# A block of dummy matmuls on the tensor engine before the attention prologue, with its own SBUF operand and semaphore

A Trainium2 kernel in raw Bass, reviewed for correctness before it was run.

## The reference

~~~python
import numpy as np
import jax
import jax.numpy as jnp
def _softmax(x, axis=-1):
    return jax.nn.softmax(x, axis=axis)
def _gelu(x):
    return jax.nn.gelu(x, approximate=True)
def _silu(x):
    return jax.nn.silu(x)
def _sigmoid(x):
    return jax.nn.sigmoid(x)
def _layernorm(x, axis=-1, eps=1e-05):
    m = jnp.mean(x, axis=axis, keepdims=True)
    v = jnp.var(x, axis=axis, keepdims=True)
    return (x - m) / jnp.sqrt(v + eps)
def _scatter_add(tgt, idx, src, axis=0):
    return tgt.at[idx].add(src)
def _segment_sum(src, seg, n):
    return jax.ops.segment_sum(src, seg, n)
kernel_name = 'mk_xattn_seq_d2_seqx_r8_9a1179'
def setup_inputs(seed: int=0):
    np.random.seed(seed)
    _w = jnp.asarray
    def _rec_inputs():
        import jax
        import jax.numpy as jnp
        _rk = jax.random.key(seed)
        x = -0.0003929 + 0.9999 * jax.random.normal(jax.random.fold_in(_rk, 1), (4, 256, 256), jnp.float32)
        _lenS = 256 - jax.random.randint(jax.random.fold_in(_rk, 7), (4,), 0, max(1, 256 // 4) + 1, jnp.int32)
        _lenS2 = 1601 - jax.random.randint(jax.random.fold_in(_rk, 8), (4,), 0, max(1, 1601 // 4) + 1, jnp.int32)
        _ctx_1024P = jax.random.normal(jax.random.fold_in(_rk, 11), (4, 16, 128), jnp.float32)
        _ctx_1024c = jax.random.dirichlet(jax.random.fold_in(_rk, 511), 0.3 * jnp.ones((16,), jnp.float32), (4, 1601))
        _ctx_1024t = jnp.einsum('bsk,bkd->bsd', _ctx_1024c, _ctx_1024P)
        _ctx_1024t = _ctx_1024t * jax.lax.rsqrt(jnp.mean(jnp.square(_ctx_1024t)) + 1e-12) * 0.953939
        ctx_1024 = 0.00191187 + 0.999416 * (_ctx_1024t + 0.3 * jax.random.normal(jax.random.fold_in(_rk, 611), (4, 1601, 128), jnp.float32))
        _validS = jnp.arange(256)[None, :] < _lenS[:, None]
        _validS2 = jnp.arange(1601)[None, :] < _lenS2[:, None]
        _causal = jnp.tril(jnp.ones((256, 256), dtype=bool))
        mask_BxS2_bk0 = jnp.logical_not(jnp.broadcast_to(_validS2[:, :], (4, 1601)))
        return (x, ctx_1024, mask_BxS2_bk0)
    x, ctx_1024, mask_BxS2_bk0 = _rec_inputs()
    def _L0_xattn_setup():
        import jax, jax.numpy as jnp
        import numpy as np
        DIM = 256
        DIM_MEDIA = 128
        HEADS = 16
        DIM_HEAD = 64
        INNER = HEADS * DIM_HEAD
        FF_INNER = 4 * DIM
        B, N_TOK, N_LAT = (4, 256, 64)
        EPS = 1e-05
        def layernorm(x, g, b):
            mu = jnp.mean(x, axis=-1, keepdims=True)
            var = jnp.var(x, axis=-1, keepdims=True)
            return (x - mu) * jax.lax.rsqrt(var + EPS) * g + b
        key = jax.random.key(seed)
        ks = jax.random.split(key, 12)
        x = jax.random.normal(ks[0], (B, N_TOK, DIM), dtype=jnp.float32)
        media = jax.random.normal(ks[1], (B, N_LAT, DIM_MEDIA), dtype=jnp.float32)
        media_mask = jax.random.randint(ks[2], (B, N_LAT), 0, 2).astype(bool)
        media_mask = media_mask.at[:, 0].set(True)
        s = lambda d: 1.0 / np.sqrt(d)
        Wq = jax.random.normal(ks[3], (DIM, INNER), dtype=jnp.float32) * s(DIM)
        Wkv = jax.random.normal(ks[4], (DIM_MEDIA, 2 * INNER), dtype=jnp.float32) * s(DIM_MEDIA)
        Wo = jax.random.normal(ks[5], (INNER, DIM), dtype=jnp.float32) * s(INNER)
        W1 = jax.random.normal(ks[6], (DIM, FF_INNER), dtype=jnp.float32) * s(DIM)
        W2 = jax.random.normal(ks[7], (FF_INNER, DIM), dtype=jnp.float32) * s(FF_INNER)
        return {'x': x, 'media': media, 'media_mask': media_mask, 'ln_q_g': jnp.ones((DIM,), jnp.float32), 'ln_q_b': jnp.zeros((DIM,), jnp.float32), 'Wq': Wq, 'Wkv': Wkv, 'Wo': Wo, 'attn_gate': jax.random.normal(ks[8], (1,), jnp.float32) * 0.5, 'ln_ff_g': jnp.ones((DIM,), jnp.float32), 'ln_ff_b': jnp.zeros((DIM,), jnp.float32), 'W1': W1, 'W2': W2, 'ff_gate': jax.random.normal(ks[9], (1,), jnp.float32) * 0.5}
    _L0_xattn_all = _L0_xattn_setup()
    _L0_xattn_in = {k: v for k, v in _L0_xattn_all.items() if k in ('ln_q_g', 'ln_q_b', 'Wq', 'Wkv', 'Wo', 'attn_gate', 'ln_ff_g', 'ln_ff_b', 'W1', 'W2', 'ff_gate')}
    del _L0_xattn_all
    def _L1_xattn_setup():
        import jax, jax.numpy as jnp
        import numpy as np
        EPS = 1e-06
        def _rmsnorm(x, w):
            var = jnp.mean(jnp.square(x), axis=-1, keepdims=True)
            return x * jax.lax.rsqrt(var + EPS) * w
        key = jax.random.key(seed)
        ks = jax.random.split(key, 6)
        B, N, M = (4, 512, 256)
        d_model, memory_dim = (256, 128)
        hidden_states = jax.random.normal(ks[0], (B, N, d_model), dtype=jnp.float32)
        memory = jax.random.normal(ks[1], (B, M, memory_dim), dtype=jnp.float32)
        W_mem = jax.random.normal(ks[2], (d_model, memory_dim), dtype=jnp.float32) / np.sqrt(memory_dim)
        W_gate = jax.random.normal(ks[3], (d_model, 2 * d_model), dtype=jnp.float32) / np.sqrt(2 * d_model)
        b_gate = jax.random.normal(ks[4], (d_model,), dtype=jnp.float32) * 0.01
        norm_w = jnp.ones((d_model,), dtype=jnp.float32)
        return {'hidden_states': hidden_states, 'memory': memory, 'W_mem': W_mem, 'W_gate': W_gate, 'b_gate': b_gate, 'norm_w': norm_w}
    _L1_xattn_all = _L1_xattn_setup()
    _L1_xattn_in = {k: v for k, v in _L1_xattn_all.items() if k in ('W_mem', 'W_gate', 'b_gate', 'norm_w')}
    del _L1_xattn_all
    return {'x': x, 'ctx_1024': ctx_1024, 'mask_BxS2_bk0': mask_BxS2_bk0, 'L0_xattn_ln_q_g': _L0_xattn_in['ln_q_g'], 'L0_xattn_ln_q_b': _L0_xattn_in['ln_q_b'], 'L0_xattn_Wq': _L0_xattn_in['Wq'], 'L0_xattn_Wkv': _L0_xattn_in['Wkv'], 'L0_xattn_Wo': _L0_xattn_in['Wo'], 'L0_xattn_attn_gate': _L0_xattn_in['attn_gate'], 'L0_xattn_ln_ff_g': _L0_xattn_in['ln_ff_g'], 'L0_xattn_ln_ff_b': _L0_xattn_in['ln_ff_b'], 'L0_xattn_W1': _L0_xattn_in['W1'], 'L0_xattn_W2': _L0_xattn_in['W2'], 'L0_xattn_ff_gate': _L0_xattn_in['ff_gate'], 'L1_xattn_W_mem': _L1_xattn_in['W_mem'], 'L1_xattn_W_gate': _L1_xattn_in['W_gate'], 'L1_xattn_b_gate': _L1_xattn_in['b_gate'], 'L1_xattn_norm_w': _L1_xattn_in['norm_w']}
def reference(x, ctx_1024, mask_BxS2_bk0, L0_xattn_ln_q_g, L0_xattn_ln_q_b, L0_xattn_Wq, L0_xattn_Wkv, L0_xattn_Wo, L0_xattn_attn_gate, L0_xattn_ln_ff_g, L0_xattn_ln_ff_b, L0_xattn_W1, L0_xattn_W2, L0_xattn_ff_gate, L1_xattn_W_mem, L1_xattn_W_gate, L1_xattn_b_gate, L1_xattn_norm_w):
    import jax
    import jax.numpy as jnp
    def _L0_xattn_ref(x, media, media_mask, ln_q_g, ln_q_b, Wq, Wkv, Wo, attn_gate, ln_ff_g, ln_ff_b, W1, W2, ff_gate):
        import jax, jax.numpy as jnp
        import numpy as np
        DIM = 256
        DIM_MEDIA = 128
        HEADS = 16
        DIM_HEAD = 64
        INNER = HEADS * DIM_HEAD
        FF_INNER = 4 * DIM
        B, N_TOK, N_LAT = (4, 256, 64)
        EPS = 1e-05
        def layernorm(x, g, b):
            mu = jnp.mean(x, axis=-1, keepdims=True)
            var = jnp.var(x, axis=-1, keepdims=True)
            return (x - mu) * jax.lax.rsqrt(var + EPS) * g + b
        scale = DIM_HEAD ** (-0.5)
        qn = layernorm(x, ln_q_g, ln_q_b)
        q = qn @ Wq * scale
        kv = media @ Wkv
        k, v = jnp.split(kv, 2, axis=-1)
        split_heads = lambda t: t.reshape(t.shape[0], t.shape[1], HEADS, DIM_HEAD).transpose(0, 2, 1, 3)
        q, k, v = (split_heads(q), split_heads(k), split_heads(v))
        sim = jnp.einsum('bhid,bhjd->bhij', q, k)
        neg_inf = jnp.finfo(sim.dtype).min
        sim = jnp.where(media_mask[:, None, None, :], sim, neg_inf)
        attn = jax.nn.softmax(sim, axis=-1)
        out = jnp.einsum('bhij,bhjd->bhid', attn, v)
        out = out.transpose(0, 2, 1, 3).reshape(x.shape[0], x.shape[1], INNER)
        attn_out = out @ Wo
        x = x + jnp.tanh(attn_gate) * attn_out
        h = layernorm(x, ln_ff_g, ln_ff_b)
        h = jax.nn.gelu(h @ W1, approximate=False) @ W2
        x = x + jnp.tanh(ff_gate) * h
        return x
    def _L1_xattn_ref(hidden_states, memory, W_mem, W_gate, b_gate, norm_w):
        import jax, jax.numpy as jnp
        import numpy as np
        EPS = 1e-06
        def _rmsnorm(x, w):
            var = jnp.mean(jnp.square(x), axis=-1, keepdims=True)
            return x * jax.lax.rsqrt(var + EPS) * w
        D = hidden_states.shape[-1]
        memory_proj = jnp.einsum('bme,de->bmd', memory, W_mem)
        scores = jnp.einsum('bnd,bmd->bnm', hidden_states, memory_proj) / jnp.sqrt(jnp.float32(D))
        attn = jax.nn.softmax(scores, axis=-1)
        memory_context = jnp.einsum('bnm,bmd->bnd', attn, memory_proj)
        gate_input = jnp.concatenate([hidden_states, memory_context], axis=-1)
        gate = jax.nn.sigmoid(jnp.einsum('bnf,df->bnd', gate_input, W_gate) + b_gate)
        fused = hidden_states + gate * memory_context
        return _rmsnorm(fused, norm_w)
    x = _L0_xattn_ref(x, ctx_1024, mask_BxS2_bk0, L0_xattn_ln_q_g, L0_xattn_ln_q_b, L0_xattn_Wq, L0_xattn_Wkv, L0_xattn_Wo, L0_xattn_attn_gate, L0_xattn_ln_ff_g, L0_xattn_ln_ff_b, L0_xattn_W1, L0_xattn_W2, L0_xattn_ff_gate)
    x = _L1_xattn_ref(x, ctx_1024, L1_xattn_W_mem, L1_xattn_W_gate, L1_xattn_b_gate, L1_xattn_norm_w)
    return x
_drawn_inputs = setup_inputs
def setup_inputs(seed=0):
    import zlib
    import numpy as np
    out = dict(_drawn_inputs(seed))
    spreads = {'L0_xattn_ln_q_g': (1.0, 0.6),
     'L0_xattn_ln_q_b': (0.0, 0.8),
     'L0_xattn_ln_ff_g': (1.0, 0.6),
     'L0_xattn_ln_ff_b': (0.0, 2.0),
     'L1_xattn_norm_w': (1.0, 0.2)}
    factors = {'L1_xattn_b_gate': 52.029}
    for name, (base, spread) in spreads.items():
        noise = np.random.default_rng([zlib.crc32(name.encode()), seed]).standard_normal(out[name].shape)
        drawn = base * np.exp(spread * noise) if base else spread * noise
        out[name] = jnp.asarray(drawn.astype(out[name].dtype))
    for name, factor in factors.items():
        out[name] = (out[name] * factor).astype(out[name].dtype)
    return out
~~~

## The kernel before

This version passed the check below.

Parts that the change does not touch are left out, as marked.

~~~python
import concourse.bass as bass
from concourse import mybir
from contextlib import ExitStack
F32 = mybir.dt.float32
F32R = mybir.dt.float32r
U8 = mybir.dt.uint8
ACT = mybir.ActivationFunctionType
ALU = mybir.AluOpType
AX = mybir.AxisListType
P = 128
BIG = 2.0 ** 100
LAG = 3
SPLIT_AT = 2
RECIPROCAL_PARTS = 4
FIRST_TURN = """S0 Q0 A10 S1 K0 A11 Q1 A12 S2 V0 P0 D L0 S3 A0 M0.0.0 M0.1.0 S4 K1 E0 L1 S5 K2 A1 E1 A2 E2 A3 L2 M0.0.1
                E3 K3 F L3 A4 M1.0.0 A5 S6 V1 S7 M1.1.0 O0.0 S8 M0.1.1 M0.0.3 A6 P1 M0.0.2 M0.1.2 M0.1.3 S9 S10 M1.0.2
                V2 A7 M1.1.2 O0.1 M1.0.1 S11 M1.0.3 M1.1.1 M1.1.3 N A8 O1.0 V3 S12 A9 R O1.1 H""".split()
ODD_TURN = """S0 Q0 K0 A10 S1 P0 Q1 L0 K1 S2 M0.0.0 A11 S3 A12 L1 M0.1.0 K2 D M1.0.0 S4 S5 L2 A0 K3 A1 E0 V4 E1 L3 A2
              A3 M0.0.1 S6 M0.0.2 M0.1.1 M0.0.3 M0.1.3 S7 M0.1.2 S8 M1.1.0 A4 M1.0.1 A5 V5 M1.1.1 M1.0.3 M1.0.2 S9 A6
              M1.1.2 M1.1.3 E2 E3 S10 V6 S11 A7 A8 N R F S12 A9 P1""".split()
EVEN_TURN = """S0 Q0 Q1 K0 K1 S1 K2 L0 P0 A10 L1 L2 A11 A12 S2 M0.0.0 A0 D E0 E1 V0 S3 V1 V2 M0.1.0 M0.0.1 M1.0.0 S4 K3
               A1 P1 M0.0.2 L3 S5 S6 M0.1.1 M0.1.2 A2 S7 M1.0.1 M1.0.2 M0.0.3 A3 M1.1.1 M0.1.3 S8 S9 M1.1.2 M1.1.0 A4
               A5 E2 E3 M1.0.3 V3 A6 M1.1.3 A7 S10 S11 A8 F N R A9 S12""".split()
LAST_BUT_ONE_TURN = """S0 A10 X K0 S1 A11 Q0 Q1 K1 B L0 K2 A12 L1 A0 L2 S2 S3 M0.0.0 D M0.1.0 Y A1 K3 A2 M0.0.1 L3 S4 S5 A3
                       M0.0.3 M0.0.2 S6 M0.1.3 M1.0.0 M0.1.2 S7 S8 M1.0.2 M1.1.0 A4 S9 M0.1.1 M1.0.1 M1.1.1 S10 S11 P0 M1.0.3
                       A5 M1.1.2 M1.1.3 S12 N A6 E0 P1 E1 E2 E3 A7 A8 R F A9 Z""".split()
LAST_TURN = """S0 T0 U0 T1 T2 S1 W0 W1 U1 T3 U2 A10 A11 A12 S2 U3 T4 C U4 A0 G0 I K0 K1 Q0 D Q1 S3 L0 G1 L1 V0 M0.0.0
               M0.1.0 A1 M0.0.1 E0 S4 K2 M1.0.0 L2 S5 P0 A2 E1 A3 K3 L3 G2 M0.1.1 G3 M0.0.3 M0.0.2 V1 E2 S6 M1.1.0 S7
               M0.1.3 A4 E3 S8 V2 M1.0.1 M1.1.1 A5 M0.1.2 S9 M1.0.3 V3 M1.0.2 S10 M1.1.2 M1.1.3 A6 A7 S11 V4 N F V5 P1
               R V6 A8 S12 A9""".split()
def attention_order(pairs, tiles):
    turns = {0: FIRST_TURN, pairs - 2: LAST_BUT_ONE_TURN, pairs - 1: LAST_TURN}
    order = []
    for j in range(pairs):
        ahead_before, before = (0, j - 1) if j else (-1, pairs - 1)
        ahead_next, following = (0, j + 1) if j + 1 < pairs else (1, 0)
        for word in turns.get(j, ODD_TURN if j % 2 else EVEN_TURN):
            kind, numbers = word[0], tuple(int(n) for n in word[1:].split(".") if n)
            if kind in "XYZBCITUWG":
                order.append((1, (kind,) + numbers))
# ... lines 41 to 54 left out
def cross_attention_kernel(nc, x, media, media_mask, ln_q_g, ln_q_b, Wq, Wkv, Wo, attn_gate,
                           ln_ff_g, ln_ff_b, W1, W2, ff_gate, W_mem, W_gate, b_gate, norm_w, out):
    BATCH, TOK, DIM = x.shape
    KEYS, MED = media.shape[1:]
    INNER = Wq.shape[1]
    FF = W1.shape[1]
    HD = 64
    PAIRS = INNER // (2 * HD)
    QT = TOK // P
    DT = DIM // P
    FT = FF // P
    KT = -(-KEYS // P)
    TAIL = KEYS - (KT - 1) * P
    GROUPS = -(-KT // 2)
    KPAD = KEYS + KEYS % 2
    assert QT == 2 and DT == 2 and MED == P and TOK == 256 and KT % 2 == 1
    CHUNKS = [(0, 402), (402, 802), (802, 1202), (1202, KPAD)]
    NCH = len(CHUNKS)
    PRING = 4
    LN_EPS, RMS_EPS = 1e-5, 1e-6
    Q_SCALE = HD ** -0.5
    L1_SCALE = float(DIM) ** -0.5
    MASK_ROW, ONE_ROW, KX = 64, 96, 97
    TURN = 3
    TUNITS = -(-KT // TURN)
    NG, NT = PAIRS * GROUPS, PAIRS * KT
    SBANKS, ABANKS = 2, 4
    BODY = attention_order(PAIRS, KT)
    assert (PAIRS, KT, GROUPS, NCH, TUNITS) == (8, 13, 7, 4, 5)
    FIRST = [key for key in BODY if key[0] == 1]
    LAST = [key for key in BODY if key[0] == 0]
    COUNTED = {"aux_full": "KVMRTWGC", "act_aux": "VRWG", "dve_aux": "LMUC", "k_hi": "K", "t_hi": "T", "q_hi": "Q",
               "q_lo": "P", "m4_ready": "N", "negm_ready": "N", "q_scale_ready": "B", "z_ready": "Z",
               "var_ready": "X", "rstd_ready": "Y", "mask_row_ready": "I"}
    EMPTIED_BY = {"K": "L", "T": "U"}
# ... lines 90 to 92 left out
    IN_FIRST, IN_BODY = ({n: counts(n, order) for n in COUNTED} for order in (FIRST, BODY))
# ... lines 94 to 100 left out
    AUX_BEFORE = {}
# ... lines 102 to 113 left out
        j, g = divmod(n, GROUPS)
        return j * GROUPS + (1 if g <= 1 else g if g < GROUPS - 1 else GROUPS)
    x_v = x.rearrange("b (t p) d -> b p t d", p=P)
    out_v = out.rearrange("b (t p) d -> b p t d", p=P)
    media_full = media[:, 0:(KT - 1) * P, :].rearrange("b (t p) e -> b p t e", p=P)
    media_tail = media[:, (KT - 1) * P:KEYS, :]
    LANES = 2
    assert BATCH % LANES == 0
    with ExitStack() as ctx:
        phase = ExitStack()
        def sb(name, shape, dt=F32):
            return ctx.enter_context(nc.sbuf_tensor(name, shape, dt))
        def ph(name, shape, dt=F32):
            return phase.enter_context(nc.sbuf_tensor(name, shape, dt))
        def sem(name):
            return ctx.enter_context(nc.semaphore(name))
        ident = sb("ident", [P, P])
        ones = sb("ones", [P, P])
        mhalf = sb("mhalf", [P, QT])
        norms = sb("norms", [P, 4, DT])
        gates = sb("gates", [P, 2])
        xs = sb("xs", [P, BATCH, QT, DIM])
        stat = sb("stat", [P, LANES, QT, 6])
        mv = sb("mv", [P, LANES, QT, 2])
        var = sb("var", [P, LANES, QT])
        rstd = sb("rstd", [P, LANES, QT])
        nat0 = sb("nat0", [P, KT, MED])
        kk = ph("kk", [P, 2, 2, 2, KPAD], F32R)
        wk_hi, wk_lo = ph("wk_hi", [P, INNER], F32R), ph("wk_lo", [P, INNER], F32R)
        wv_hi, wv_lo = ph("wv_hi", [P, INNER], F32R), ph("wv_lo", [P, INNER], F32R)
        wo = ph("wo", [P, PAIRS, DIM])
        wq = ph("wq", [P, DT, INNER])
        normrows = ph("normrows", [4 * DT, P])
        mt_hi, mt_lo = ph("mt_hi", [MED, KPAD], F32R), ph("mt_lo", [MED, KPAD], F32R)
        mask8 = ph("mask8", [P, KEYS], U8)
        msum = ph("msum", [P, 4])
        qs = ph("qs", [P, 1])
        z = ph("z", [P, QT, DIM])
        zt = ph("zt", [P, DT, TOK])
        qf = ph("qf", [P, PAIRS, TOK])
        ot = ph("ot", [P, PAIRS, TOK])
        qh = ph("qh", [P, 2, 2 * TOK], F32R)
        qm = ph("qm", [KX, 2 * TOK], F32R)
        ql = ph("ql", [KX, 2, 2 * TOK], F32R)
        v = ph("v", [P, 2, KT, 2 * P])
        pe_ring = ph("p_ring", [P, PRING, 1024])
        stage = pe_ring[:, :, :].rearrange("p a b -> p (a b)")
        raw_kv = stage[:, 0:2 * INNER]
        acc = ph("acc", [P, 1024])
        mx = ph("mx", [P, 4, NCH])
        m4 = ph("m4", [P, 4])
        negm = ph("negm", [P, 4])
        rec = ph("rec", [P, TOK])
        phase.close()
        w1 = ph("w1", [P, DT, FF])
# ... lines 169 to 184 left out
        gms_hi, gms_lo = lanes("t_gm_hi", [MED, TOK], F32R), lanes("t_gm_lo", [MED, TOK], F32R)
        p1s = lanes("t_p1", [P, QT, KPAD])
        pts = lanes("t_pt", [P, KT, TOK])
        uts = lanes("t_u", [MED, TOK])
        cxs = lanes("t_cx", [P, QT, DIM])
        cts = lanes("t_ct", [P, DT, TOK])
        gate_s = lanes("t_gate", [P, QT, DIM])
        fuseds = lanes("t_fused", [P, QT, DIM])
        squares = lanes("t_square", [P, QT, DIM])
        ress = lanes("t_res", [P, QT, DIM])
        l1top = lanes("t_top", [P, 2])
        l1max = lanes("t_max", [P, QT])
        l1den = lanes("t_den", [P, QT])
        l1rec = lanes("t_rec", [P, QT])
        l1sum = lanes("t_sum", [P, QT])
        ctx.enter_context(phase)
        psum = ctx.enter_context(nc.psum_tensor("psum", [P, 4096], F32))
        score_bank, aux, o_bank = ([psum[:, 512 * i:512 * (i + 1)] for i in some]
                                   for some in (range(0, SBANKS), range(SBANKS, 6), range(6, 8)))
        wide = psum[:, 0:2048]
        side = [psum[:, 512 * i:512 * (i + 1)] for i in (4, 5)]
        lane_psum = [psum[:, 2048 * lane:2048 * (lane + 1)] for lane in range(LANES)]
        lane_bank = [[lane_psum[lane][:, 512 * i:512 * (i + 1)] for i in range(4)] for lane in range(LANES)]
        NAMES = """norms_in norms_psum norms_ready kv_in wq_in weights_in consts identity slot1_rows kv_hi kv_split gates_ready
            gate_weights_in wmt_psum wmt_ready late_weights_in
            x0_in x_in media_in mask_in mask_rows0 mask_rows1 mask_row_ready q_scale_ready var_ready rstd_ready z_ready
            t_hi q_hi q_lo aux_full act_aux dve_aux k_hi m4_ready negm_ready s_full p_ready av_done acc_done
            den_full rec_ready norm_done attn_proj x1_ready dve_step tail_step""".split()
        LANE_NAMES = """media_in media_t_psum media_hi media_lo pad_ready var_ready rstd_ready z_ready zt_psum zt_ready
            ff1_psum gelu_ready ff2_psum x2_ready x2t_psum x2t_ready gm_psum gm_hi_ready gm_lo_ready l1_scores
            l1_max l1_exp pt_psum pt_act pt_dve u_psum u_ready ctx_psum ctx_ready ct_psum ct_ready gate_psum
            gate_ready fused_ready square_ready ssq_ready rms_ready out_ready out_stored""".split()
        S = {n: sem("s_" + n) for n in NAMES}
        S.update({(n, lane): sem(f"s_{n}_{lane}") for n in LANE_NAMES for lane in range(LANES)})
        DVE_STEPS = 5
        TAIL_STEPS = 7 * LANES
        START = {"mask_rows0": 16, "mask_rows1": 16, "den_full": 1, "norm_done": 2, "x1_ready": 1, "s_full": 1,
                 "p_ready": SBANKS, "av_done": PRING, "acc_done": PRING + 1}
        START.update({(n, lane): by for n, by in (("u_psum", 1), ("gate_ready", 1), ("out_stored", 16))
                      for lane in range(LANES)})
        def need(eng, name, b, per, k):
            eng.wait_ge(S[name], b * per + (k + START.get(name, 0)))
        def need_item(eng, name, b, ahead, item, back=0):
            value, per = count(name, ahead, item)
            twice = 2 if name == "k_hi" else 1
            need(eng, name, b, twice * per, twice * value - back)
        def emptied(eng, b, ahead, item):
            kind = EMPTIED_BY.get(item[0], item[0])
            need_item(eng, "dve_aux" if kind in COUNTED["dve_aux"] else "act_aux", b, ahead, (kind,) + item[1:])
        def split_mm(dst, parts):
            for n, (a, m) in enumerate(parts):
                mm = nc.tensor.matmul(dst, a, m, start=(n == 0), stop=(n == len(parts) - 1))
            return mm
        def rows_of(t):
            return P if t < KT - 1 else TAIL
# ... lines 240 to 243 left out
        def _(sp):
# ... lines 245 to 254 left out
            sp.dma_start(wq[:, :, :], Wq.rearrange("(t p) n -> p t n", p=P)).then_inc(S["wq_in"], 16)
            for dst, src in (
                (wo[:, :, :], Wo.rearrange("(t p) n -> p t n", p=P)),
                (gates[:, 0:1], attn_gate.rearrange("(a n) -> a n", a=1).broadcast_to([P, 1])),
                (gates[:, 1:2], ff_gate.rearrange("(a n) -> a n", a=1).broadcast_to([P, 1])),
            ):
                sp.dma_start(dst, src).then_inc(S["weights_in"], 16)
            for i in range(1, BATCH):
                sp.dma_start(xs[:, i, :, :], x_v[i, :, :, :]).then_inc(S["x_in"], 16)
# ... lines 264 to 284 left out
            need(sp, "s_full", BATCH, NT, 0)
            for dst, src in (
                (raw_wg[:, :, :], W_gate.rearrange("(t p) n -> p t n", p=P)),
                (wm[:, :, :], W_mem.rearrange("(t p) n -> p t n", p=P)),
                (bgate[:, :], b_gate.rearrange("(a n) -> a n", a=1)),
            ):
                sp.dma_start(dst, src).then_inc(S["gate_weights_in"], 16)
            for dst, src in (
                (w1[:, :, :], W1.rearrange("(t p) n -> p t n", p=P)),
                (w2[:, :, :], W2.rearrange("(t p) n -> p t n", p=P)),
                (normw[:, :], norm_w.rearrange("(a n) -> a n", a=1).broadcast_to([P, DIM])),
            ):
                sp.dma_start(dst, src).then_inc(S["late_weights_in"], 16)
            with sp.Fori(0, BATCH // LANES) as it:
                for lane in range(LANES):
# ... lines 300 to 310 left out
        def _(pool):
# ... lines 312 to 320 left out
            def sums(b, next_batch):
                for j in range(PAIRS):
                    n0 = j * GROUPS
                    need(pool, "p_ready", b, NT, j * KT + 4)
                    need(pool, "den_full", b, PAIRS, j)
                    nc.gpsimd.tensor_tensor(acc[:, :], pe_ring[:, n0 % PRING, :], pe_ring[:, (n0 + 1) % PRING, :],
                                            ALU.add).then_inc(S["acc_done"], 1)
# ... lines 328 to 353 left out
            with pool.Fori(0, BATCH - 1) as b:
                sums(b, True)
            sums(BATCH - 1, False)
            with pool.Fori(0, BATCH // LANES) as it:
# ... lines 358 to 364 left out
        def _(act):
            def attention(b, order):
                for ahead, item in order:
# ... lines 368 to 377 left out
                    if kind in COUNTED["aux_full"] and kind not in "MC":
                        need_item(act, "aux_full", b, ahead, item)
                        bank = aux[aux_bank(ahead, item)]
                    if kind == "T":
                        c0, c1 = turned(j)
                        nc.scalar.copy(mt_hi[:, c0:c1], bank[:, 0:c1 - c0]).then_inc(S["t_hi"], 1)
                    elif kind == "W":
                        nc.scalar.activation(zt[:, j, :], bank[:, 0:TOK], ACT.Identity,
                                             scale=norms[:, 0, j:j + 1], bias=norms[:, 1, j:j + 1])\
                            .then_inc(S["act_aux"], 1)
                    elif kind == "G":
                        if j == 0:
                            need_item(act, "dve_aux", b, ahead, ("C",))
                        if order is not FIRST:
                            need_item(act, "q_lo", b, 0, ("P", 2 * j + 1, 1))
                        nc.scalar.activation(qf[:, 2 * j:2 * j + 2, :], bank.rearrange("p (a q) -> p a q", a=2),
                                             ACT.Copy, scale=qs[:, 0:1]).then_inc(S["act_aux"], 1)
                    elif kind == "K":
# ... lines 396 to 399 left out
                        for h in range(2):
                            src = bank[h * HD:(h + 1) * HD, 0:c1 - c0]
                            nc.scalar.copy(kk[0:HD, :, j % 2, h, c0:c1],
                                           src.unsqueeze(1).broadcast_to([HD, 2, c1 - c0])).then_inc(S["k_hi"], 1)
                    elif kind == "V":
                        u = item[2]
# ... lines 406 to 409 left out
                        nc.scalar.copy(v[0:n, j % 2, 2 * u:2 * u + w, :],
                                       bank[0:n, 0:w * 256].rearrange("p (t n) -> p t n", t=w))\
                            .then_inc(S["act_aux"], 1)
                    elif kind == "R":
                        nc.scalar.copy(ql[ONE_ROW:ONE_ROW + 1, j % 2, :], bank[ONE_ROW:ONE_ROW + 1, :])\
                            .then_inc(S["act_aux"], 1)
                    elif kind == "S":
# ... lines 417 to 433 left out
            nc.scalar.copy(wmt[:, :], side[0][:, 0:DIM]).then_inc(S["wmt_ready"], 1)
            need(act, "x1_ready", BATCH, 1, 0)
            with act.Fori(0, BATCH // LANES) as it:
                for lane in range(LANES):
# ... lines 438 to 469 left out
                    for u in range(0, GROUPS, 2):
                        need(act, ("pt_psum", lane), it, GROUPS, u + 1)
                        r = rows_of(2 * u)
                        w = 2 if 2 * u + 1 < KT else 1
                        nc.scalar.copy(pts[lane][0:r, 2 * u:2 * u + w, :],
                                       lane_bank[lane][u % 4][0:r, 0:w * TOK].rearrange("p (t q) -> p t q", t=w))\
                            .then_inc(S["pt_act", lane], 1)
                for lane in range(LANES):
                    need(act, ("u_psum", lane), it, 1, 1)
                    nc.scalar.copy(uts[lane][:, :], lane_bank[lane][3][:, 0:TOK]).then_inc(S["u_ready", lane], 1)
                for lane in range(LANES):
                    need(act, ("ct_psum", lane), it, 1, 1)
                    nc.scalar.copy(cts[lane][:, :, :], lane_bank[lane][2].rearrange("p (t q) -> p t q", t=DT))\
                        .then_inc(S["ct_ready", lane], 1)
                for lane in range(LANES):
                    need(act, ("gate_psum", lane), it, 1, 1)
                    nc.scalar.activation(gate_s[lane][:, :, :], lane_bank[lane][3].rearrange("p (t d) -> p t d", t=QT),
                                         ACT.Tanh, scale=0.5).then_inc(S["gate_ready", lane], 1)
                for lane in range(LANES):
                    need(act, ("fused_ready", lane), it, 1, 1)
                    for t in range(QT):
                        last = nc.scalar.activation(squares[lane][:, t, :], fuseds[lane][:, t, :], ACT.Square,
                                                    accum_out=l1sum[lane][:, t:t + 1])
                    last.then_inc(S["square_ready", lane], 1)
        @block.vector
        def _(dve):
            steps = [0]
            nc.vector.memset(ones[:, :], 1.0)
            nc.vector.memset(kk[HD:ONE_ROW, 1, 0, :, :].bitcast(F32), 0.0)
            nc.vector.memset(qm[HD:KX, :].bitcast(F32), 0.0)
            nc.vector.memset(ql[HD:KX, :, :].bitcast(F32), 0.0)
            nc.vector.memset(mt_hi[:, KEYS:KPAD].bitcast(F32), 0.0)
            nc.vector.memset(mt_lo[:, KEYS:KPAD].bitcast(F32), 0.0).then_inc(S["dve_step"], 1)
            dve.wait_ge(S["dve_step"], 1)
            nc.vector.memset(kk[MASK_ROW:MASK_ROW + 1, 1, 0, :, KEYS:KPAD].bitcast(F32), -BIG)
            nc.vector.memset(qm[MASK_ROW:MASK_ROW + 1, :].bitcast(F32), 1.0)
            nc.vector.memset(ql[MASK_ROW:MASK_ROW + 1, :, :].bitcast(F32), 1.0).then_inc(S["consts"], 1)
            dve.wait_ge(S["x0_in"], 16)
            def attention(b, order):
                steps[0] = 0
                def step(instruction):
                    steps[0] += 1
                    instruction.then_inc(S["dve_step"], 1)
                    dve.wait_ge(S["dve_step"], b * DVE_STEPS + (DVE_STEPS + steps[0] + 1))
                for ahead, item in order:
                    kind, j = item[0], None if len(item) == 1 else item[1]
                    if order is FIRST and item == ("T", SPLIT_AT):
                        for i, (lo, hi) in enumerate(((wk_lo, wk_hi), (wv_lo, wv_hi))):
                            dve.wait_ge(S["kv_hi"], i + 1)
                            nc.vector.tensor_tensor(lo[:, :], raw_kv[:, i * INNER:(i + 1) * INNER],
                                                    hi[:, :].bitcast(F32), ALU.subtract).then_inc(S["kv_split"], 1)
                    if kind == "X":
                        for t in range(QT):
                            last = nc.vector.bn_stats(stat[:, 0, t, :], xs[:, b + 1, t, :])
                        step(last)
# ... lines 525 to 562 left out
                    elif kind == "Q":
                        h, s = item[2], j % 2
                        if h == 0:
# ... lines 566 to 568 left out
                            if order is not FIRST or j:
                                before = (ahead, j - 1) if j else (0, PAIRS - 1)
                                need_item(dve, "dve_aux", b, before[0], ("M", before[1], 1, 1, NCH - 1))
                        src = qf[h * HD:(h + 1) * HD, j, :]
                        cols = slice(h * TOK, (h + 1) * TOK)
                        nc.vector.tensor_copy(qh[0:HD, s, cols], src)
                        nc.vector.tensor_copy(qh[HD:P, s, cols], src)
                        nc.vector.tensor_copy(qm[0:HD, cols], src).then_inc(S["q_hi"], 1)
                    elif kind == "P":
                        h, s = item[2], j % 2
                        need_item(dve, "q_hi", b, ahead, ("Q", j, h))
                        part = slice(h * HD, (h + 1) * HD)
                        cols = slice(h * TOK, (h + 1) * TOK)
                        nc.vector.tensor_tensor(ql[0:HD, s, cols], qf[part, j, :], qh[part, s, cols].bitcast(F32),
                                                ALU.subtract).then_inc(S["q_lo"], 1)
                    elif kind == "L":
                        c0, c1 = CHUNKS[item[2]]
                        keys = ("K",) + item[1:]
                        bank, s = aux[aux_bank(ahead, keys)], j % 2
                        for h in range(2):
                            need_item(dve, "k_hi", b, ahead, keys, 1 - h)
                            last = nc.vector.tensor_tensor(kk[HD:P, 0, s, h, c0:c1], bank[h * HD:(h + 1) * HD, 0:c1 - c0],
                                                           kk[0:HD, 0, s, h, c0:c1].bitcast(F32), ALU.subtract)
                        last.then_inc(S["dve_aux"], 1)
# ... lines 593 to 603 left out
                    elif kind == "E":
                        i, w = item[2], TOK // RECIPROCAL_PARTS
                        if i == 0:
                            need(dve, "norm_done", b, PAIRS, j)
                            need(dve, "den_full", b, PAIRS, j + 1)
                        nc.vector.reciprocal(rec[:, i * w:(i + 1) * w], o_bank[j % 2][:, TOK + i * w:TOK + (i + 1) * w])\
                            .then_inc(S["rec_ready"], 1)
                    elif kind == "F":
                        need(dve, "rec_ready", b, PAIRS * RECIPROCAL_PARTS, (j + 1) * RECIPROCAL_PARTS)
                        nc.vector.tensor_tensor(ot[:, j, :], o_bank[j % 2][:, 0:TOK], rec[:, :], ALU.mult)\
                            .then_inc(S["norm_done"], 1)
                    elif kind == "H":
                        need(dve, "attn_proj", b, 1, 1)
                        for t in range(QT):
                            last = nc.vector.scalar_tensor_tensor(
                                xs[:, b, t, :], o_bank[1][:, t * DIM:(t + 1) * DIM], gates[:, 0:1],
                                xs[:, b, t, :], ALU.mult, ALU.add)
                        last.then_inc(S["x1_ready"], 1)
                assert steps[0] in (0, DVE_STEPS), steps[0]
            attention(-1, FIRST)
# ... lines 624 to 627 left out
            attention(BATCH - 1, LAST)
            need(dve, "x1_ready", BATCH, 1, 0)
            for lane in range(LANES):
                nc.vector.memset(mts_hi[lane][:, KEYS:KPAD].bitcast(F32), 0.0)
                nc.vector.memset(mts_lo[lane][:, KEYS:KPAD].bitcast(F32), 0.0).then_inc(S["pad_ready", lane], 1)
            with dve.Fori(0, BATCH // LANES) as it:
                steps[0] = 0
                def step(instruction):
                    steps[0] += 1
                    instruction.then_inc(S["tail_step"], 1)
                    dve.wait_ge(S["tail_step"], it * TAIL_STEPS + steps[0])
                for lane in range(LANES):
                    for t in range(QT):
# ... lines 641 to 691 left out
                    for t in range(QT):
                        last = nc.vector.tensor_scalar(cxs[lane][:, t, :], lane_bank[lane][1][:, t * DIM:(t + 1) * DIM],
                                                       l1rec[lane][:, t:t + 1], None, ALU.mult)
                    last.then_inc(S["ctx_ready", lane], 1)
                for lane in range(LANES):
                    gate, fused = gate_s[lane][:, :, :], fuseds[lane][:, :, :]
                    need(dve, ("gate_ready", lane), it, 1, 1)
                    step(nc.vector.tensor_scalar(gate, gate, 0.5, 0.5, ALU.mult, ALU.add))
                    step(nc.vector.tensor_tensor(fused, gate, cxs[lane][:, :, :], ALU.mult))
                    nc.vector.tensor_tensor(fused, fused, x2s[lane][:, :, :], ALU.add).then_inc(S["fused_ready", lane], 1)
                for lane in range(LANES):
                    need(dve, ("square_ready", lane), it, 1, 1)
                    nc.vector.tensor_scalar(var[:, lane, :], l1sum[lane][:, :], 1.0 / DIM, RMS_EPS, ALU.mult, ALU.add)\
                        .then_inc(S["ssq_ready", lane], 1)
                for lane in range(LANES):
                    need(dve, ("rms_ready", lane), it, 1, 1)
                    if lane == 0:
                        dve.wait_ge(S["late_weights_in"], 16 * 3)
                    need(dve, ("out_stored", lane), it, 16, 0)
                    for t in range(QT):
                        nc.vector.scalar_tensor_tensor(ress[lane][:, t, :], fuseds[lane][:, t, :],
                                                       rstd[:, lane, t:t + 1], normw[:, :],
                                                       ALU.mult, ALU.mult).then_inc(S["out_ready", lane], 1)
            assert steps[0] == TAIL_STEPS, steps[0]
        @block.tensor
        def _(pe):
            mm = nc.tensor.matmul
            pe.wait_ge(S["identity"], 3)
            def transpose_tokens(dst, src):
                for t in range(DT):
                    for q in range(QT):
                        last = nc.tensor.transpose(dst[:, t * TOK + q * P:t * TOK + (q + 1) * P],
                                                   src[:, q, t * P:(t + 1) * P], ident[:, :])
                return last
            def attention(b, order):
                for ahead, item in order:
                    kind, j = item[0], None if len(item) == 1 else item[1]
                    if order is FIRST and item == ("K", 0, 0):
                        pe.wait_ge(S["kv_split"], 2)
                    if order is FIRST and item == ("W", 0):
                        pe.wait_ge(S["norms_in"], 16 * 4)
                        nc.tensor.transpose(o_bank[1][:, 0:4 * DT], normrows[:, :], ident[0:4 * DT, 0:4 * DT])\
                            .then_inc(S["norms_psum"], 1)
                    if order is FIRST and item == ("G", 0):
                        pe.wait_ge(S["wq_in"], 16)
                    if kind in COUNTED["aux_full"]:
                        bank = aux[aux_bank(ahead, item)]
                        if (order is FIRST, (ahead, item)) in AUX_BEFORE:
                            emptied(pe, b, *AUX_BEFORE[order is FIRST, (ahead, item)])
                    if kind == "T":
                        if j == 0:
                            need(pe, "media_in", b, 32, 64)
                        for i, t in enumerate(range(TURN * j, min(TURN * (j + 1), KT))):
                            r = rows_of(t)
                            last = nc.tensor.transpose(bank[:, i * P:i * P + r], nat0[0:r, t, :], ident[0:r, 0:r])
                        last.then_inc(S["aux_full"], 1)
                    elif kind == "W":
                        need(pe, "z_ready", b, 1, 2)
                        for q in range(QT):
                            last = nc.tensor.transpose(bank[:, q * P:(q + 1) * P], z[:, q, j * P:(j + 1) * P], ident[:, :])
                        last.then_inc(S["aux_full"], 1)
                    elif kind == "C":
                        need(pe, "q_scale_ready", b, 1, 2)
                        mm(bank[:, 0:1], ones[MASK_ROW:MASK_ROW + 1, :], msum[MASK_ROW:MASK_ROW + 1, 2:3],
                           start=True, stop=True).then_inc(S["aux_full"], 1)
                    elif kind == "G":
                        need_item(pe, "act_aux", b, ahead, ("W", DT - 1))
                        for i in range(2):
                            c0 = (2 * j + i) * P
                            for t in range(DT):
                                last = mm(bank[:, i * TOK:(i + 1) * TOK], wq[:, t, c0:c0 + P], zt[:, t, :],
                                          start=(t == 0), stop=(t == DT - 1))
                        last.then_inc(S["aux_full"], 1)
                    elif kind == "K":
# ... lines 766 to 768 left out
                        w = slice(j * P, (j + 1) * P)
                        split_mm(bank[:, 0:c1 - c0], [(wk_hi[:, w], mt_hi[:, c0:c1]), (wk_hi[:, w], mt_lo[:, c0:c1]),
                                                      (wk_lo[:, w], mt_hi[:, c0:c1])]).then_inc(S["aux_full"], 1)
                    elif kind == "V":
                        w = slice(j * 256, (j + 1) * 256)
                        for i, t in enumerate(range(2 * item[2], min(2 * item[2] + 2, KT))):
                            r = rows_of(t)
                            k = slice(t * P, t * P + r)
                            last = split_mm(bank[0:r, i * 256:(i + 1) * 256],
                                            [(mt_hi[:, k], wv_hi[:, w]), (mt_hi[:, k], wv_lo[:, w]),
                                             (mt_lo[:, k], wv_hi[:, w])])
                        last.then_inc(S["aux_full"], 1)
                    elif kind == "M":
# ... lines 782 to 789 left out
                        q0 = h * TOK + t * P
                        mm(bank[:, 0:c1 - c0], qm[:, q0:q0 + P], kk[0:KX, 1, j % 2, h, c0:c1],
                           start=True, stop=True).then_inc(S["aux_full"], 1)
                    elif kind == "R":
                        need_item(pe, "negm_ready", b, ahead, ("N", j))
                        for i in range(4):
                            last = mm(bank[ONE_ROW:ONE_ROW + 1, i * P:(i + 1) * P], negm[:, i:i + 1], ident[:, :],
                                      start=True, stop=True)
                        last.then_inc(S["aux_full"], 1)
                    elif kind == "S":
# ... lines 800 to 808 left out
                        for h in range(2):
                            q = slice(h * TOK, (h + 1) * TOK)
                            dst = score_bank[m % SBANKS][0:r, q]
                            mm(dst, kk[:, 0, s, h, k], qh[:, s, q], start=True, stop=False)
                            last = mm(dst, kk[0:KX, 1, s, h, k], ql[:, s, q], start=False, stop=True)
                        last.then_inc(S["s_full"], 1)
                    elif kind == "A":
# ... lines 816 to 820 left out
                        if t == 0:
                            if j == 1:
                                need(pe, "x1_ready", b, 1, ahead)
                            else:
                                need(pe, "norm_done", b, PAIRS, jj - 1)
                            need_item(pe, "act_aux", b, ahead, ("V", j // 2, GROUPS - 1))
                        r = rows_of(t)
                        for h in range(2):
                            d0 = (j % 2) * P + h * HD
                            last = mm(o_bank[s][h * HD:(h + 1) * HD, 0:TOK], v[0:r, (j // 2) % 2, t, d0:d0 + HD],
                                      pe_ring[0:r, n % PRING, i * 512 + h * TOK:i * 512 + (h + 1) * TOK],
                                      start=(t == 0), stop=(t == KT - 1))
                        if i == 1 or t == KT - 1:
                            last.then_inc(S["av_done"], 1)
                    elif kind == "D":
# ... lines 836 to 845 left out
                        for h in range(2):
                            last = mm(o_bank[j % 2][h * HD:(h + 1) * HD, TOK:2 * TOK], ones[:, 0:HD],
                                      acc[:, h * TOK:(h + 1) * TOK], start=True, stop=True)
                        last.then_inc(S["den_full"], 1)
                    elif kind == "O":
                        t, part = item[1:]
                        if t == 0 and part == 0:
                            need(pe, "norm_done", b, PAIRS, PAIRS)
                        for i in range(part * PAIRS // 2, (part + 1) * PAIRS // 2):
                            last = mm(o_bank[1][:, t * DIM:(t + 1) * DIM], ot[:, i, t * P:(t + 1) * P], wo[:, i, :],
                                      start=(i == 0), stop=(i == PAIRS - 1))
                        if t == QT - 1 and part == 1:
                            last.then_inc(S["attn_proj"], 1)
            attention(-1, FIRST)
            pe.wait_ge(S["weights_in"], 16 * 3)
# ... lines 861 to 863 left out
            pe.wait_ge(S["wmt_ready"], 1)
            need(pe, "x1_ready", BATCH, 1, 0)
            with pe.Fori(0, BATCH // LANES) as it:
                for lane in range(LANES):
# ... lines 868 to 880 left out
                for lane in range(LANES):
                    need(pe, ("zt_ready", lane), it, 1, 1)
                    for f in range(FT):
                        if f == FT // 2:
                            need(pe, ("media_lo", lane), it, 2, 2)
                        for t in range(DT):
                            last = mm(lane_psum[lane][:, f * TOK:(f + 1) * TOK], w1[:, t, f * P:(f + 1) * P],
                                      zts[lane][:, t, :], start=(t == 0), stop=(t == DT - 1))
                        if f % 4 == 3:
# ... lines 890 to 962 left out
_INS = ['x', 'ctx_1024', 'mask_BxS2_bk0', 'L0_xattn_ln_q_g', 'L0_xattn_ln_q_b', 'L0_xattn_Wq', 'L0_xattn_Wkv',
        'L0_xattn_Wo', 'L0_xattn_attn_gate', 'L0_xattn_ln_ff_g', 'L0_xattn_ln_ff_b', 'L0_xattn_W1', 'L0_xattn_W2',
        'L0_xattn_ff_gate', 'L1_xattn_W_mem', 'L1_xattn_W_gate', 'L1_xattn_b_gate', 'L1_xattn_norm_w']
def kernel(**inputs):
# ... lines 967 to 972 left out
    for name in _INS:
        a = _np.ascontiguousarray(inputs[name])
        arrays[f"in_{name}_dram"] = a
        args.append(nc.dram_tensor(f"in_{name}_dram", a.shape, _mybir.dt.from_np(a.dtype), kind="ExternalInput").ap())
    shape = inputs['x'].shape
    args.append(nc.dram_tensor("out_0_dram", shape, _mybir.dt.float32, kind="ExternalOutput").ap())
# ... lines 979 to 982 left out
~~~

## The change

The tensor engine otherwise idles at the start of the kernel while weights, media and the identity arrive, so the first real matmuls meet a cold clock. The change fills a constant tile `warm` on the vector engine and has the tensor engine run 82 throwaway matmuls on it, in several shapes, row tiles and dtypes. They write into score banks 0 and 1 and output bank 6, which hold nothing yet. No result is read, and the real work follows behind the old `identity` wait.

~~~diff
--- before.py
+++ after.py
@@ -137,8 +137,9 @@
         mv = sb("mv", [P, LANES, QT, 2])
         var = sb("var", [P, LANES, QT])
         rstd = sb("rstd", [P, LANES, QT])
         nat0 = sb("nat0", [P, KT, MED])
+        warm = sb("warm", [P, 512], F32R)
         kk = ph("kk", [P, 2, 2, 2, KPAD], F32R)
         wk_hi, wk_lo = ph("wk_hi", [P, INNER], F32R), ph("wk_lo", [P, INNER], F32R)
         wv_hi, wv_lo = ph("wv_hi", [P, INNER], F32R), ph("wv_lo", [P, INNER], F32R)
         wo = ph("wo", [P, PAIRS, DIM])
@@ -208,9 +209,9 @@
         NAMES = """norms_in norms_psum norms_ready kv_in wq_in weights_in consts identity slot1_rows kv_hi kv_split gates_ready
             gate_weights_in wmt_psum wmt_ready late_weights_in
             x0_in x_in media_in mask_in mask_rows0 mask_rows1 mask_row_ready q_scale_ready var_ready rstd_ready z_ready
             t_hi q_hi q_lo aux_full act_aux dve_aux k_hi m4_ready negm_ready s_full p_ready av_done acc_done
-            den_full rec_ready norm_done attn_proj x1_ready dve_step tail_step""".split()
+            den_full rec_ready norm_done attn_proj x1_ready dve_step tail_step warm_ready""".split()
         LANE_NAMES = """media_in media_t_psum media_hi media_lo pad_ready var_ready rstd_ready z_ready zt_psum zt_ready
             ff1_psum gelu_ready ff2_psum x2_ready x2t_psum x2t_ready gm_psum gm_hi_ready gm_lo_ready l1_scores
             l1_max l1_exp pt_psum pt_act pt_dve u_psum u_ready ctx_psum ctx_ready ct_psum ct_ready gate_psum
             gate_ready fused_ready square_ready ssq_ready rms_ready out_ready out_stored""".split()
@@ -493,8 +494,9 @@
                     last.then_inc(S["square_ready", lane], 1)
         @block.vector
         def _(dve):
             steps = [0]
+            nc.vector.memset(warm[:, :].bitcast(F32), 0.75).then_inc(S["warm_ready"], 1)
             nc.vector.memset(ones[:, :], 1.0)
             nc.vector.memset(kk[HD:ONE_ROW, 1, 0, :, :].bitcast(F32), 0.0)
             nc.vector.memset(qm[HD:KX, :].bitcast(F32), 0.0)
             nc.vector.memset(ql[HD:KX, :, :].bitcast(F32), 0.0)
@@ -715,8 +717,34 @@
             assert steps[0] == TAIL_STEPS, steps[0]
         @block.tensor
         def _(pe):
             mm = nc.tensor.matmul
+            pe.wait_ge(S["warm_ready"], 1)
+            warm32 = warm[:, :].bitcast(F32)
+            spare = [psum[:, 512 * i:512 * (i + 1)] for i in (0, 1, 6)]
+            def heat(src, bank, r0, rows, n, cols=P):
+                mm(spare[bank][0:cols, 0:n], src[r0:r0 + rows, 0:cols], src[r0:r0 + rows, 0:n], start=True, stop=True)
+            for i in range(14):
+                heat(warm, i % 2, 0, P, 512)
+            for i in range(8):
+                heat(warm, i % 2, 0, P, 256)
+            for i in range(12):
+                heat(warm, i % 2, 64 * (i % 2), 64, 256)
+            for i in range(6):
+                heat(warm, 0, 0, 64, 256)
+            for i in range(8):
+                heat(warm, i % 2, 64 * (i % 2), 64, 512)
+            for i in range(6):
+                heat(warm32, i % 2, 64 * (i % 2), 64, 256)
+            for i in range(3):
+                heat(warm32, 0, 0, 64, 256)
+            for i in range(9):
+                heat(warm, i % 3, 32 * (i % 3), 32, 256)
+            for i in range(8):
+                heat(warm, i % 2, 0, P, 128)
+            for i in range(4):
+                heat(warm, i % 2, 64 * (i % 2), 64, 256)
+                heat(warm, 2, 0, P, 256)
             pe.wait_ge(S["identity"], 3)
             def transpose_tokens(dst, src):
                 for t in range(DT):
                     for q in range(QT):
~~~

## The check

The check is the build for the chip, then a run in the instruction-level simulator with its race detector on. The run must end, and the outputs must be finite and agree with the reference within bounds. The ways it can end:

A. it passes
B. a data race: two accesses to the same memory (SBUF, PSUM or DRAM) that nothing orders, a PSUM bank conflict among them
C. a semaphore race: a wait that different increments can meet, or an increment or clear that is not ordered with a wait and can change what the wait sees
D. deadlock or hang: instructions wait on each other for ever, whether the build finds the cycle, the simulator stops, or the run times out
E. NaN or inf turns up in an output or on the way
F. wrong values: finite, but they differ from the reference by more than the check allows
G. a read of memory that was never written or still holds another tile's data, or an access out of bounds
H. the build refuses the kernel: no space, an operand or instruction that the hardware rules do not allow, or a check of the builder such as low-precision accumulation
I. the chip stops the program with an error

## The review, before the run

**Operand `warm`.** The only writer is `nc.vector.memset(warm[:, :].bitcast(F32), 0.75)`, which covers all 128 partitions and 512 columns. The only reader is the tensor engine, after `pe.wait_ge(S["warm_ready"], 1)`. The memset carries the single increment, and neither side sits in a loop, so the count is one against one. No later code writes the tile. It is allocated with `sb`, so the second-phase tensors cannot reuse its bytes.

**Deadlock.** The memset is the vector engine's first instruction and waits on nothing. The old `pe.wait_ge(S["identity"], 3)` still follows, so no cycle appears.

**PSUM banks 0, 1 and 6.** `spare` maps to both score banks and `o_bank[0]`. Real use of these banks begins with `S` and `A` items in `attention(-1, FIRST)`, after all heat matmuls. `attention(-1, FIRST)` also uses the aux banks 2 to 5 and `o_bank[1]`, which is bank 7. In the attention phase, scalar and vector reads of banks 0, 1 and 6 stand behind a wait on `s_full` or `den_full`, which the tensor engine raises after all heat matmuls. The Trainium skill's PSUM page says matmuls start and complete in program order, so write after write on this engine is ordered. The old code relies on the same order: only the second head's matmul carries `s_full` for a whole bank.

**Accumulate bits.** Every heat matmul is `start=True, stop=True`, so no group stays open. The later real groups in these banks begin with `start=True` (`S`, `D`) or `start=(t == 0)` (`A`). Stale 0.75 products cannot enter a sum.

**Row tiles in one bank.** The same page warns that different row tiles writing one bank and quadrant can collide.
- The alternating loops pair rows 0 with bank 0 and rows 64 with bank 1.
- The 32-row loop gives rows 0, 32 and 64 the banks 0, 1 and 6.
- The doubtful seam is bank 1: rows 64–127 in the last `warm32` alternating call, then rows 32–63 at `i = 1` of the 32-row loop. Three fp32 matmuls on rows 0–63 and one on rows 0–31 lie between. Those three share row groups and must follow one another, so the older write has ended in practice.

**Shapes and legality.** The output is [128, n] with n at most 512 fp32, exactly one bank. Row starts are 0, 32 and 64. All n are even, as the kernel's padding to `KPAD` suggests F32R wants. The output always starts at partition 0 with 128 columns, so F32R gets no column tiling. F32R with 64 or 32 rows at a non-zero start is new here; the visible F32R operands start at partition 0 with 97 or 128 rows. F32 at row 64 already exists in item `C`. Filling an F32R tile through an F32 bitcast already exists for `qm` and `mt_hi`, and 0.75 has a one-bit fraction.

**SBUF space.** `warm` adds 2048 bytes per partition.
- The persistent tiles come to about 18.1 KB with it.
- The attention phase comes to about 177.9 KB, of which `kk` is 51,264 and `v` 26,624.
- The total of about 196 KB is below the roughly 208 KiB (212,992 bytes) usable. The second phase, partly hidden, estimates close to the same.
- Both phases shift by the same 2048 bytes, so the late weight loads still land on the same dead attention tiles.

**Semaphores.** 48 plain names plus 39 × 2 lane names give 126, below the 256 on the core, of which some are reserved. `warm_ready` is not shared, so no wait can be met by another increment.

**Numerics.** The largest product is 128 × 0.5625 = 72, finite and never read. No real operand, wait value or order changed.

**Least trust.** The heat loops deserve the least trust, for two reasons: repeated unsynchronised `start=True` writes into the same banks from different row tiles, and F32R on partial row tiles. In-order completion closes the first. No rule seen here forbids the second.

Chances: A 87%, B 5%, C 1%, D 1%, E 0.5%, F 1%, G 0.5%, H 3.5%, I 0.5%.

Forecast: A

## The result

The version passed the check. It also gave the right result on a Trainium2 chip.

## An earlier try

An earlier version of this change failed with a data race:

~~~text
PsumBankConflict: PSUM bank conflict (core 0): PE WRITE(psum) and the earlier PE WRITE(psum) both use PSUM bank 7, partitions 0-31, and nothing orders them: the earlier instruction is PE instruction #65 and engine PE is only synchronized with PE instructions through #0. PSUM collision: two Tensor Engine matmuls from different row tiles (stationary operands at SBUF partitions 96 and 0, tiling mode 32x128) write the same PSUM bank quadrant (partitions 0-127 and 0-127) without ordering. The PE array runs different row tiles of one tiling mode concurrently; on trn2 this is NRT error 1004 (PSUM_COLLISION) at 4 or more fp32 columns per matmul and silently wrong sums at 1-2 columns. Order the two with a semaphore wait, or put them on different banks. (neuron-cc's scheduler fences such pairs, in a pass concourse does not run; Tile serializes the accesses to each PSUM bank.)
Prior Instruction I-4534 :  PE Matmult out=[dt.float32@psum_set+3584:[[4096, 128], [1, 256]]] in=[dt.float32r@warm_set+49152:[[512, 32], [1, 256]], dt.float32r@warm_set+49152:[[512, 32], [1, 128]]] start_tensor_calc=True stop_tensor_calc=True tile_size=(32, 128) tile_position=(96, 0) 
[cut]
~~~

From that version to this one:

~~~diff
--- before.py
+++ after.py
@@ -714,42 +714,42 @@
                         nc.vector.scalar_tensor_tensor(ress[lane][:, t, :], fuseds[lane][:, t, :],
                                                        rstd[:, lane, t:t + 1], normw[:, :],
                                                        ALU.mult, ALU.mult).then_inc(S["out_ready", lane], 1)
             assert steps[0] == TAIL_STEPS, steps[0]
         @block.tensor
         def _(pe):
             mm = nc.tensor.matmul
             pe.wait_ge(S["warm_ready"], 1)
             warm32 = warm[:, :].bitcast(F32)
-            spare = [psum[:, 512 * i:512 * (i + 1)] for i in (0, 1, 6, 7)]
+            spare = [psum[:, 512 * i:512 * (i + 1)] for i in (0, 1, 6)]
             def heat(src, bank, r0, rows, n, cols=P):
                 mm(spare[bank][0:cols, 0:n], src[r0:r0 + rows, 0:cols], src[r0:r0 + rows, 0:n], start=True, stop=True)
             for i in range(14):
                 heat(warm, i % 2, 0, P, 512)
             for i in range(8):
                 heat(warm, i % 2, 0, P, 256)
             for i in range(12):
                 heat(warm, i % 2, 64 * (i % 2), 64, 256)
             for i in range(6):
                 heat(warm, 0, 0, 64, 256)
             for i in range(8):
                 heat(warm, i % 2, 64 * (i % 2), 64, 512)
             for i in range(6):
                 heat(warm32, i % 2, 64 * (i % 2), 64, 256)
             for i in range(3):
                 heat(warm32, 0, 0, 64, 256)
-            for i in range(8):
-                heat(warm, i % 4, 32 * (i % 4), 32, 256)
+            for i in range(9):
+                heat(warm, i % 3, 32 * (i % 3), 32, 256)
             for i in range(8):
                 heat(warm, i % 2, 0, P, 128)
             for i in range(4):
                 heat(warm, i % 2, 64 * (i % 2), 64, 256)
-                heat(warm, 2 + i % 2, 0, P, 256)
+                heat(warm, 2, 0, P, 256)
             pe.wait_ge(S["identity"], 3)
             def transpose_tokens(dst, src):
                 for t in range(DT):
                     for q in range(QT):
                         last = nc.tensor.transpose(dst[:, t * TOK + q * P:t * TOK + (q + 1) * P],
                                                    src[:, q, t * P:(t + 1) * P], ident[:, :])
                 return last
             def attention(b, order):
                 for ahead, item in order:
~~~

## Which parts matter

Each of these was run through the same check:

- the change without its part at lines 497 to 497 (from `nc.vector.memset(ones[:, :], 1.0)`) of the kernel before: deadlocked ("DeadlockException: Deadlock detected! / simulate(): machine quiescent with 54 timeline(s) still parked — deadlock: /   core 0 I-2465: parked on SemWait { wait: SyncWait { sync_type: semaphore, id: 127, ant_name: Some("s_t_hi"), wait_mode: sem_ge_imm, wait_value: Some(1), wait_reg: None }, receive_overhead_ns: 7 }")
- the change without its part at lines 719 to 719 (from `pe.wait_ge(S["identity"], 3)`) of the kernel before: passed the check

## Why

**Row tiles in one bank.** This was the real risk, and the earlier try decides it. That version failed because two matmuls from different row tiles of one tiling mode wrote one bank with no wait between them. In this version each bank has one row tile per mode among the heat matmuls:
- 64-row mode: `heat(warm, i % 2, 64 * (i % 2), 64, 256)` and its siblings put rows 0 in bank 0 and rows 64 in bank 1. The `heat(warm, 0, 0, 64, 256)` and `warm32` loops keep that pairing.
- 32-row mode: `heat(warm, i % 3, 32 * (i % 3), 32, 256)` puts rows 0, 32 and 64 in banks 0, 1 and 6.

In the alternating loops and the 32-row loop, bank index and row start come from the same remainder, so within a loop they cannot drift apart. A slip such as `32 * (i % 4)` beside `i % 3` would put row 96 into bank 0 after row 0 of the same mode. That slip was not run.

**Heat against the kernel's own small matmuls.** In the failing version the 32-row loop also wrote bank 7, from row 96, at trips 3 and 7. There are 57 heat matmuls before that loop, so trip 7 is the 65th, which fits the tool's `#65` if the first heat is number 1.

The later instruction is cut from the message. It is a 32-row tile at row 0 that writes partitions 0-127 of bank 7. Among the printed lines the match is `nc.tensor.transpose(o_bank[1][:, 0:4 * DT], normrows[:, :], ident[0:4 * DT, 0:4 * DT])`, which has 8 rows and targets `o_bank[1]`. Full-array heats into bank 7 stood between the two, and the tool still found no order.

Dropping bank 7 from `spare` removes that pair. The printed first uses of banks 0, 1 and 6 (`S`, `A`, `D`) contract over 65 rows or more, so none is a 32-row or 64-row tile.

**Heat against readers.** The printed vector reads of bank 6 in the attention phase stand behind a wait on `den_full`, which the `D` matmuls raise after the whole heat block. The scalar reads of banks 0 and 1 are in lines left out; the check reported no race on them.

**Stale sums.** Every heat is `start=True, stop=True`, and the printed attention groups in these banks open with `start=True` or `start=(t == 0)`. No product of 0.75 enters their sums.

**The semaphore.** In the run without the memset line, `pe.wait_ge(S["warm_ready"], 1)` is the tensor engine's first instruction, and the only increment, first in the vector block, is gone. The tensor engine never reaches the `T` transposes, scalar gets no `aux_full`, and `t_hi` is never raised. The `s_t_hi` wait that the tool printed is therefore a consequence. With the line in place it is one increment for one wait, outside any loop.

**Side effects of the tile.** Without the tensor-engine block the kernel also passed. Under this check the added tile, semaphore and memset are therefore harmless alone, and the outputs pass with or without the heat.

**Not settled.** The three edits that removed bank 7 were not run one by one. Bank 1 is written from row 64 in 64-row mode and later from row 32 in 32-row mode. The check accepts this, but no run isolates it. Whether the heat saves time is not shown.

## On a chip

The version gave the right result on a Trainium2 chip, so no harmful collision showed there. The Trainium skill's PSUM page reports the collision for different row tiles of one tiling mode. Bank 1 being reached from two modes rests only on the two passes, and any gain in speed rests on nothing shown.

## The review in hindsight

The forecast was right, and the deciding facts are in the review. It found that `attention(-1, FIRST)` also uses "the aux banks 2 to 5 and `o_bank[1]`, which is bank 7", and it listed which rows go to which bank in the alternating loops and the 32-row loop. Together these show that the heat avoids the bank of the small `normrows` transpose.

The reason given for closing the main suspicion is weak, however. "In-order completion closes the first" and "the older write has ended in practice" argue from program order and distance. The earlier try shows that, for row tiles of one mode, the check accepts neither: the two writes to bank 7 were in program order, many heats apart, and were still reported.

A stronger argument was one step away. Sort the heats by tiling mode and see that within a mode each bank has a single row start. Then look for 32-row and 64-row matmuls in the old code, such as the 8-row `normrows` transpose and the one-row item `C`, and see that neither writes bank 0, 1 or 6. The seam in bank 1 that the review worried about crosses two modes, so the tool's rule does not name it.

## What to carry to other kernels

When matmuls with fewer than 128 contraction rows are added, list for each PSUM bank the row tiles that write it, grouped by tiling mode, and include the small matmuls and transposes the kernel already had. Two row tiles of one mode that write one bank and quadrant need a semaphore wait that covers the earlier matmul's completion or an explicit drain between them, or different banks; to this check, program order and other matmuls in between do not count. Tiles of different modes in one bank passed here, but nothing shown makes that safe in general. For a new wait at the head of an engine's stream, find its one increment: if that is lost, the hang can be reported at a wait far downstream.
